# A change to a kernel

A Trainium2 kernel in raw Bass. Each change is traced through the code before it is run; then its result is given, and at the end why.

## The inputs

From the reference program:

~~~python
kernel_name = 'mk_gnn_resnorm_d4_gnn_r32_5e44c4'
~~~

The reference program's inputs, by name, type and shape:

~~~text
x: float32 [50000, 64]
src: int32 [50000]
dst: int32 [50000]
edge_attr_16: float32 [50000, 16]
edge_attr_64: float32 [50000, 64]
edge_type_3: int32 [50000]
edge_weight: float32 [50000]
node_type_2: int32 [50000]
L0_gnn_We1: float32 [192, 128]
L0_gnn_be1: float32 [128]
L0_gnn_We2: float32 [128, 64]
L0_gnn_be2: float32 [64]
L0_gnn_Wn1: float32 [192, 128]
L0_gnn_bn1: float32 [128]
L0_gnn_Wn2: float32 [128, 64]
L0_gnn_bn2: float32 [64]
L1_gnn_W: float32 [64, 64]
L1_gnn_b: float32 [64]
L2_gnn_W1: float32 [2, 64, 64]
L2_gnn_b1: float32 [2, 64]
L2_gnn_W2: float32 [2, 64, 64]
L2_gnn_b2: float32 [2, 64]
L2_gnn_W3: float32 [2, 64, 64]
L2_gnn_b3: float32 [2, 64]
L2_gnn_W4: float32 [2, 64, 64]
L2_gnn_b4: float32 [2, 64]
L2_gnn_W5: float32 [3, 16, 64]
L2_gnn_b5: float32 [3, 64]
L3_gnn_W: float32 [64, 192]
L3_gnn_b: float32 [64]
~~~

## The kernel

This version passes the check below. Parts that the changes do not touch are left out, as marked.

~~~python
import math
from contextlib import ExitStack, contextmanager
import concourse.bass as bass
from concourse import mybir
P = 128
N = 50000
D = 64
HID = 128
F_EDGE = 16
NODE_TYPES = 2
EDGE_TYPES = 3
TILES = 4
GROUP = TILES * P
GROUPS = 2 * -(-N // (2 * GROUP))
WIDE = 8
WIDE_GROUPS = GROUPS * TILES // WIDE
# ... lines 17 to 24 left out
WINDOW_TILES = WIDE + 1
# ... lines 26 to 48 left out
    def __init__(self, it, k, ahead=2):
        self.it, self.k, self.ahead = it, k, ahead
        self.g, self.h, self.round = it * 2 + k, k % 2, it + k // 2
# ... lines 52 to 71 left out
        self.it, self.made, self.base = 0, 0, 0
# ... lines 73 to 79 left out
        self.it, self.base, self.made = it, self.base + self.made, 0
    def leave(self, rounds):
        assert self.made == self.per_round, self.made
        self.it, self.base, self.made = 0, self.base + rounds * self.made, 0
class Turn:
    def __init__(self, it, k, fixed):
        self.it, self.k, self.fixed = it, k, fixed
        self.g, self.h, self.round = it * 2 + k, k % 2, it + k // 2
        self.tiles = bass.ds(self.g * WIDE, WIDE)
        self.exists = not fixed or 0 <= k < WIDE_GROUPS
    def at(self, d):
        return Turn(self.it, self.k + d, self.fixed)
# ... lines 92 to 115 left out
def build(nc, io):
    with ExitStack() as whole:
# ... lines 118 to 165 left out
        numbers_all = sb("numbers_all", [P, WIDE_GROUPS, 2, WINDOW_TILES])
        index_all = sb("index_all", [P, WIDE_GROUPS, 3, WINDOW_TILES], i32)
# ... lines 168 to 208 left out
        def edge_buffers(c, tag):
# ... lines 210 to 230 left out
            hw = eb("hw", [P, TILES, 2 * D])
# ... lines 232 to 404 left out
        def compare_bands(S, numbers, tiles=range(WINDOW_TILES)):
# ... lines 406 to 609 left out
        class Norm:
# ... lines 611 to 622 left out
            def scale(self, dve, link, out, g, std, done):
# ... lines 624 to 632 left out
        def projection_biases(centred):
            with ExitStack() as c:
                s = c.enter_context(phase_semaphores(nc, f"pb{int(centred)}_", ("loaded", "link")))
                b1234, rest, top = [c.enter_context(nc.sbuf_tensor(f"pb{int(centred)}_{n}", [PART_ROWS, WIDE, 4 * D], dt))
                                    for n, dt in (("b1234", f32), ("rest", f32), ("top", bf16))]
                mean = c.enter_context(nc.sbuf_tensor(f"pb{int(centred)}_mean", [PART_ROWS, WIDE], f32))
# ... lines 639 to 657 left out
        def general():
          with ExitStack() as only:
# ... lines 660 to 671 left out
            with ExitStack() as c:
# ... lines 673 to 681 left out
                degree, kept, not_positive, safe, root, rroot, at_least_1, positive = numbers(
# ... lines 683 to 845 left out
            def edge_sums(tag, gathered_from, sums, signed):
                before, adds_before = gathers_a, adds
                with ExitStack() as c:
# ... lines 849 to 861 left out
                    def _(pool):
                        def gather(t, h, it):
# ... lines 864 to 867 left out
                            index = gidx[h] if signed else idx[h]
# ... lines 869 to 968 left out
            with ExitStack() as c:
# ... lines 970 to 979 left out
                ntype, log = numbers("ntype", "log")
# ... lines 981 to 1146 left out
                def _(dve):
# ... lines 1148 to 1151 left out
                    def kept(b):
# ... lines 1153 to 1180 left out
            def edge_attention():
                with ExitStack() as c:
# ... lines 1183 to 1236 left out
                    def _(dve):
                        FW = F_EDGE * EDGE_TYPES
                        with dve.Fori(0, STEPS, 1) as it:
                            link, end = linker(dve, s["link"], it, 20)
                            for h in range(2):
# ... lines 1242 to 1273 left out
                                score = small[1][:, TILES:2 * TILES]
                                link(nc.vector.tensor_scalar(score, small[1][:, 0:TILES], HEAD_DIM ** -0.5, None, ALU.mult))
                                link(nc.vector.tensor_reduce(small[2][:, 0:TILES], score.unsqueeze(2), AX.X, ALU.max))
                                nc.vector.tensor_tensor(small[2][:, TILES:2 * TILES], score, small[2][:, 0:TILES], ALU.subtract).then_inc(s["score"], 1)
# ... lines 1278 to 1281 left out
                                nc.vector.tensor_tensor(msg[:, :, 0:D], hw[:, :, 0:D], over_features(small[5][:, 0:TILES]), ALU.mult).then_inc(s["msg"], 1)
# ... lines 1283 to 1335 left out
            with ExitStack() as c:
# ... lines 1337 to 1342 left out
                v, x3 = rows("v"), rows("x3_", D, 2)
# ... lines 1344 to 1346 left out
                x3_psum, pair_psum = bank[0], wide_bank[1:3]
# ... lines 1348 to 1392 left out
                        pool.tensor_copy(x_all[:, b.tiles, :], x3[b.h][:]).then_inc(s["kept"], 1)
# ... lines 1394 to 1463 left out
            with ExitStack() as c:
# ... lines 1465 to 1530 left out
                def _(dve):
# ... lines 1532 to 1536 left out
                    def step(b, first, last):
# ... lines 1538 to 1548 left out
                        dve.wait_ge(stored[b.h], b.round * 16 + stored_at[b.h])
# ... lines 1550 to 1555 left out
        def per_group(cols):
            return cols.unsqueeze(2).to_broadcast([P, WIDE, D])
        def first_node_stage():
            with ExitStack() as c:
# ... lines 1560 to 1569 left out
                v, scaled, tenth = rows("v"), rows("scaled"), rows("tenth")
                degree, safe = [c.enter_context(nc.sbuf_tensor(f"f0_{n}", [P, WIDE_GROUPS * WIDE], f32)) for n in ("degree", "safe")]
                positive = c.enter_context(nc.sbuf_tensor("f0_positive", [P, WIDE_GROUPS * WIDE], f32))
# ... lines 1573 to 1610 left out
                def _(pe):
                    def transposes(b):
                        if b.at(-1).exists:
                            pe.wait_ge(s["in_T"], b.g)
                        pe.wait_ge(loaded[b.h], b.round * 64 + 64)
# ... lines 1616 to 1667 left out
                    pe.wait_ge(s["scaled"], 3)
# ... lines 1669 to 1671 left out
                def _(act):
                    def inputs(b):
# ... lines 1674 to 1677 left out
                        nc.scalar.activation(receivedT[:], received_psum[:], ACT.Copy).then_inc(s["in_T"], 1)
                    def pairs_copied(b):
# ... lines 1680 to 1682 left out
                        nc.scalar.activation(x1T[:], pair_psum[:], ACT.Copy).then_inc(s["x1_T"], 1)
# ... lines 1684 to 1686 left out
                        nc.scalar.activation(tenth[:], x1[b.h][:], ACT.Copy, scale=ALPHA).then_inc(s["tenth"], 1)
# ... lines 1688 to 1692 left out
                    def step(b):
# ... lines 1694 to 1700 left out
                        if b.exists:
                            norm.act_square(act, b.g, s["centred"], s["square"])
# ... lines 1703 to 1709 left out
                def _(pool):
                    links = Links(pool, s["pool_link"], 2 * 3, passed)
                    link = links.link
                    def double(b):
                        if b.at(-2).exists:
                            pool.wait_ge(s["centred"], b.g - 1)
                        pool.wait_ge(loaded[b.h], b.round * 64 + 64)
# ... lines 1717 to 1720 left out
                    def own_part(b):
# ... lines 1722 to 1724 left out
                        if b.at(-2).exists:
                            pool.wait_ge(stored[b.h], b.round * 32)
                        pool.sem_inc(passed, 1)
                        link(pool.tensor_tensor(scaled[:], moved[b.h][:], per_group(dis_all[:, b.tiles]), ALU.mult))
                        link(pool.tensor_tensor(scaled[:], scaled[:], b_conv[:].unsqueeze(1).to_broadcast([P, WIDE, D]), ALU.add))
                        pool.wait_ge(s["tenth"], b.g + 1)
                        pool.tensor_tensor(own[b.h][:], scaled[:], tenth[:], ALU.add).then_inc(s["own"], 1)
                    def step(b):
                        if b.k == 0 and b.fixed:
# ... lines 1734 to 1738 left out
                        if b.exists:
                            pool.wait_ge(s["x1"], b.g + 1)
                            pool.sem_inc(passed, 1)
                            pool.tensor_copy(x_all[:, b.tiles, :], x1[b.h][:]).then_inc(s["kept"], 1)
                    pool.wait_ge(s["scaled"], 3)
# ... lines 1744 to 1747 left out
                def _(dve):
# ... lines 1749 to 1761 left out
                    for half in range(2):
                        part = Wpair[half * D:(half + 1) * D, half, :]
                        dve.tensor_scalar(part, part, 1.0 - ALPHA, None, ALU.mult).then_inc(s["scaled"], 1)
                    dve.tensor_scalar(b_conv[:], b_conv[:], 1.0 - ALPHA, None, ALU.mult).then_inc(s["scaled"], 1)
# ... lines 1766 to 1771 left out
                    def moved_rows(b):
                        dve.wait_ge(s["conv"], b.g + 1)
                        if b.at(-2).exists:
                            dve.wait_ge(s["own"], b.g - 1)
                            dve.wait_ge(stored[b.h], b.round * 32)
                        nc.vector.tensor_tensor(moved[b.h][:], wide_rows(pair_psum), per_group(dis_all[:, b.tiles]), ALU.mult
                                                ).then_inc(s["moved"], 1)
                    def step(b):
# ... lines 1780 to 1786 left out
                        if b.exists:
                            norm.variance(dve, link, b.g, s["square"], s["var"])
                            if b.at(-2).exists:
                                dve.wait_ge(s["own"], b.g - 1)
                                dve.wait_ge(s["kept"], b.g - 1)
                            norm.scale(dve, link, x1[b.h][:], b.g, s["std"], s["x1"])
# ... lines 1793 to 1796 left out
        class Sums:
            def __init__(self, c, tag, s):
                def buf(name, shape, dt=f32):
                    return [c.enter_context(nc.sbuf_tensor(f"{tag}{name}{h}", shape, dt)) for h in range(2)]
                K = WINDOW_TILES
                self.s = s
                self.index, self.S = buf("index", [P, K], i32), buf("S", [P, K, 3 * P], bf16)
                self.rest, self.third = buf("rest", [P, K, D]), buf("third", [P, K, D], bf16)
                self.numbers = buf("numbers", [P, 2, K])
            def take_index(self, b, column):
                nc.vector.tensor_scalar(self.index[b.h][:], index_all[:, bass.ds(b.g, 1), column, :].rearrange("p g k -> p (g k)"),
                                        1.0, None, ALU.mult).then_inc(self.s["index"], 1)
            def dve_remainder(self, dve, b, rows):
                if b.at(-2).exists:
                    dve.wait_ge(self.s["agg"], b.g - 1)
                nc.vector.tensor_tensor(self.rest[b.h][:], rows[:], high(rows[:]), ALU.subtract).then_inc(self.s["remainder"], 1)
# ... lines 1813 to 1827 stand in the diff
                    last.then_inc(self.s["S"], 1)
            def matmuls(self, pe, b, rows, to):
                pe.wait_ge(self.s["split"], b.g + 1)
                pe.wait_ge(self.s["S"], b.g + 1)
                pe.sem_inc(pe_passed, 1)
                parts = high(rows[:]), high(self.rest[b.h][:]), self.third[b.h][:]
                sum_bands(self.S[b.h], lambda k, part: parts[part][:, k, :], lambda t: to[:, t * D:(t + 1) * D]).then_inc(self.s["agg"], 1)
        SUM_NAMES = ("index", "numbers", "S", "remainder", "split", "agg", "rows_loaded0", "rows_loaded1", "link", "sp_passed")
        def message_stage():
            with ExitStack() as c:
                s = c.enter_context(phase_semaphores(nc, "m1_", (
                    "cols_loaded", "idx", "gathered0", "gathered1", "edges_loaded0", "edges_loaded1", "x_loaded0", "x_loaded1", "dst_loaded", "feat_loaded", "src_loaded",
                    "win_loaded", "rows_loaded", "transposed", "cat_T", "r", "r_first", "r_rest", "r_second", "r_split", "across",
                    "hidden", "hidden_T", "typed", "w", "w_out", "w_stored", "out", "msg", "remainder", "split", "in_remainder", "in_split",
                    "msg_stored0", "msg_stored1", "same", "scat_idx", "sums", "rows", "sent_done0", "sent_done1",
                    "win_f", "relative", "relative_stored", "columns", "kept_columns", "numbers", "S", "ew_parts", "agg", "recv", "recv_stored",
# ... lines 1844 to 1858 left out
                K = WINDOW_TILES
# ... lines 1860 to 1886 left out
                in_third, S = buf("in_third", [P, K, D + 4], bf16), buf("S", [P, K, 3 * P], bf16)
# ... lines 1888 to 1898 left out
                def _(sp):
                    def edges_of(b):
                        return bass.ds(b.g * (WIDE * P), WIDE * P)
                    def load_x(b):
# ... lines 1903 to 1905 left out
                        start = sp.value_load(node_starts[0:1, bass.ds(b.g, 1)], min_val=0, max_val=ROWS)
                        sp.dma_start(xT[b.h], io["x_T"][:, bass.ds(start, WINDOW)]).then_inc(x_loaded[b.h], 16)
# ... lines 1908 to 1913 left out
                    def load_window(b):
# ... lines 1915 to 1919 left out
                        start = sp.value_load(starts[0:1, bass.ds(b.g * WIDE, 1)], min_val=0, max_val=ROWS)
                        for to, name in ((win_i[0:K, :], "dst_lin"), (win_i[32:32 + K, :], "src_lin"), (win_f[64:64 + K, :], "ew_lin")):
                            sp.dma_start(to, io[name][bass.ds(start, WINDOW)].rearrange("(k p) -> k p", p=P)).then_inc(s["win_loaded"], 16)
# ... lines 1923 to 1927 left out
                    def load_receivers(b):
# ... lines 1929 to 1931 left out
                        sp.dma_start(dst_row[:].rearrange("p t j -> p (t j)"), edge_dst_t[bass.ds(b.g, 1), :].to_broadcast([P, WIDE * P])).then_inc(s["dst_loaded"], 16)
# ... lines 1933 to 1938 left out
                    def load_parts(b):
                        n = b.at(1) if b.at(1).exists else b
                        sp.wait_ge(msg_stored[n.h], (n.round + 1) * 16)
                        sp.sem_inc(s["sp_passed"], 1)
                        sp.wait_ge(msg_stored[1 - n.h], (n.at(-1).round + 1) * 16)
# ... lines 1944 to 1948 left out
                        sp.dma_start(in_rows, messages_t[bass.ds(start, WINDOW), :].rearrange("(k p) d -> p k d", p=P)).then_inc(s["rows_loaded"], 16)
                    def step(b):
# ... lines 1951 to 1981 left out
                        if b.exists:
                            sp.wait_ge(s["relative"], b.g + 1)
                            sp.sem_inc(s["sp_passed"], 1)
                            sp.dma_start(dst_rows_t[bass.ds(b.g, 1), :].rearrange("g (k p) -> (g k) p", p=P), relative[:]).then_inc(s["relative_stored"], 16)
# ... lines 1986 to 2032 left out
                def _(pe):
                    def transposes(b, half):
                        if b.at(-1).exists:
                            pe.wait_ge(s["cat_T"], b.g * 2 - 1 + half)
                        if half == 0:
                            pe.wait_ge(gathered[b.h], (b.round + 1) * (16 * WIDE))
# ... lines 2039 to 2042 left out
                    def receivers(b, i):
                        if i == 0:
                            pe.wait_ge(x_loaded[b.h], (b.round + 1) * 16)
# ... lines 2046 to 2051 left out
                    def hidden(b, half):
# ... lines 2053 to 2055 left out
                        if half == 0:
                            pe.wait_ge(edges_loaded[b.h], (b.round + 1) * 16)
# ... lines 2058 to 2225 left out
                def _(dve):
# ... lines 2227 to 2279 left out
                    def take_index(b):
                        if b.at(-2).exists:
                            dve.wait_ge(gathered[b.h], b.round * (16 * WIDE))
                            dve.wait_ge(s["scat_idx"], b.g - 1)
                        nc.vector.tensor_copy(idx[b.h][:], src_cols[:, b.tiles]).then_inc(s["idx"], 1)
# ... lines 2285 to 2320 left out
                        nc.vector.tensor_tensor(msg[b.h], wide_rows(edge_psum), be2[:].unsqueeze(1).to_broadcast([P, WIDE, D]), ALU.add).then_inc(s["msg"], 1)
# ... lines 2322 to 2342 left out
                    def window_rows(b):
# ... lines 2344 to 2349 left out
                        nc.vector.tensor_tensor(relative[:], win_f[0:K, :], row_base[:, bass.ds(b.g, 1)].to_broadcast([K, P]), ALU.subtract).then_inc(s["relative"], 1)
                    def keep_columns(b):
# ... lines 2352 to 2359 left out
                        nc.vector.scalar_tensor_tensor(of_group(index_all, 1), src, 2.0, negative[:], ALU.mult, ALU.add).then_inc(s["kept_columns"], 1)
                    def bands(b):
                        if b.at(-1).exists:
                            dve.wait_ge(s["agg"], b.g * 2)
                        nc.vector.tensor_scalar(numbers[:], numbers_all[:, bass.ds(b.g, 1), :, :].rearrange("p g n k -> p (g n) k"),
                                                1.0, None, ALU.mult).then_inc(s["numbers"], 1)
                        dve.wait_ge(s["numbers"], b.g + 1)
                        link(nc.vector.tensor_copy(ew_parts[:, :, 0], numbers[:, 1, :]))
                        link(nc.vector.tensor_tensor(ew_rest[:], numbers[:, 1, :], ew_parts[:, :, 0], ALU.subtract))
                        link(nc.vector.tensor_copy(ew_parts[:, :, 1], ew_rest[:]))
                        nc.vector.tensor_tensor(ew_parts[:, :, 2], ew_rest[:], ew_parts[:, :, 1], ALU.subtract).then_inc(s["ew_parts"], 1)
                        compare_bands(S, numbers).then_inc(s["S"], 1)
# ... lines 2372 to 2406 left out
        def convolution():
            with ExitStack() as c:
# ... lines 2409 to 2411 left out
                rows_loaded, own_loaded, types_loaded, h_stored = [[s[f"{n}{h}"] for h in range(2)] for n in (
                    "rows_loaded", "own_loaded", "types_loaded", "h_stored")]
                rows, numbers = wide_buffers(c, "f1_")
                K = WINDOW_TILES
# ... lines 2416 to 2419 left out
                o, neg, exped, v, centred, square = [rows(n) for n in ("o", "neg", "exped", "v", "centred", "square")]
                total, mean, sum_sq, log, rstd, rstd_1, rstd_0 = numbers("total", "mean", "sum_sq", "log", "rstd", "rstd_1", "rstd_0")
# ... lines 2422 to 2428 left out
                def _(sp):
# ... lines 2430 to 2434 left out
                    def load_types(b):
# ... lines 2436 to 2438 left out
                        sp.dma_start(types[b.h][:], io["ntype_rows"][:, bass.ds(b.g * P, P)]).then_inc(types_loaded[b.h], 16)
# ... lines 2440 to 2458 left out
                def _(pool):
                    def step(b):
                        if not b.exists:
                            return
                        pool.wait_ge(s["index"], b.g + 1)
# ... lines 2464 to 2466 left out
                        for k in range(K):
                            pool.indirect_dma_start(in_rows[b.h][:, k, :], None, y1_t,
                                                    bass.IndirectOffsetOnAxis(ap=sums.index[b.h][:, k:k + 1], axis=0)
                                                    ).then_inc(rows_loaded[b.h], 16)
# ... lines 2471 to 2506 left out
                def _(act):
                    act.preload_act_table_set("natural_log_exp_and_others")
                    def exponential(b):
                        act.wait_ge(s["o"], b.g + 1)
                        nc.scalar.activation(neg[:], o[:], ACT.Relu, scale=-1.0).then_inc(s["neg"], 1)
                        act.wait_ge(s["neg"], b.g + 1)
                        nc.scalar.activation(exped[:], neg[:], ACT.Exp, scale=-1.0).then_inc(s["exp"], 1)
                    def pair_copied(b, pair):
# ... lines 2515 to 2518 left out
                        nc.scalar.activation(h_out[:, 2 * pair:2 * pair + 2, :], out[:, :, 0:3 * D], ACT.Copy)
                        nc.scalar.activation(x_all[:, bass.ds(b.g * WIDE + 2 * pair, 2), :], out[:, :, 3 * D:4 * D], ACT.Copy).then_inc(s["h"], 1)
                    def root(b):
                        act.wait_ge(s["sum_sq"], b.g + 1)
                        nc.scalar.activation(log[:], sum_sq[:], ACT.Ln, bias=ln_eps[:, 0:1], scale=1.0 / D).then_inc(s["log"], 1)
                        act.wait_ge(s["log"], b.g + 1)
                        nc.scalar.activation(rstd[:], log[:], ACT.Exp, scale=-0.5).then_inc(s["rstd"], 1)
                    def squared(b):
                        act.wait_ge(s["centred"], b.g + 1)
                        nc.scalar.activation(square[:], centred[:], ACT.Square).then_inc(s["square"], 1)
                    def typed_copied(b):
# ... lines 2530 to 2532 left out
                        nc.scalar.activation(typedT[:], typed_psum[:], ACT.Copy).then_inc(s["typed_T"], 1)
# ... lines 2534 to 2552 left out
                def _(dve):
                    links = Links(dve, s["link"], 2 * 6)
                    link = links.link
                    def weigh(b):
                        if b.at(-2).exists:
                            dve.wait_ge(s["agg"], b.g - 1)
                        dve.wait_ge(rows_loaded[b.h], (b.round + 1) * 16 * K)
                        weights = numbers_all[:, bass.ds(b.g, 1), 1, :].rearrange("p g k -> p (g k)")
                        nc.vector.tensor_tensor(weighed[b.h][:], in_rows[b.h][:], weights.unsqueeze(2).to_broadcast([P, K, D]), ALU.mult).then_inc(s["weighed"], 1)
                    def convolved(b):
                        dve.wait_ge(s["agg"], b.g + 1)
                        dve.wait_ge(own_loaded[b.h], (b.round + 1) * 16)
                        link(nc.vector.tensor_tensor(o[:], wide_rows(agg_psum[b.h]), per_group(dis_all[:, b.tiles]), ALU.mult))
                        nc.vector.tensor_tensor(o[:], o[:], own[b.h][:], ALU.add).then_inc(s["o"], 1)
                    def centre(b):
                        dve.wait_ge(s["o"], b.g + 1)
                        dve.wait_ge(s["exp"], b.g + 1)
# ... lines 2570 to 2572 left out
                        nc.vector.scalar_tensor_tensor(centred[:], per_group(total[:]), -1.0 / D, v[:], ALU.mult, ALU.add).then_inc(s["centred"], 1)
                    def compare_types(b):
                        if b.at(-2).exists:
                            dve.wait_ge(s["proj"], b.g * 4 - 4)
                        dve.wait_ge(types_loaded[b.h], (b.round + 1) * 16)
                        nc.vector.tensor_scalar(onehotT[b.h][:], types[b.h][:], odd[0:PART_ROWS, 0:1], None, ALU.is_equal).then_inc(s["onehot"], 1)
                    def scale(b):
                        dve.wait_ge(s["rstd"], b.g + 1)
                        link(nc.vector.tensor_tensor(rstd_1[:], rstd[:], ntype_all_f[:, b.tiles], ALU.mult))
                        link(nc.vector.tensor_tensor(rstd_0[:], rstd[:], rstd_1[:], ALU.subtract))
                        if b.at(-1).exists:
                            dve.wait_ge(s["typed_psum"], b.g)
                        nc.vector.tensor_tensor(x_typed[:, :, D:2 * D], centred[:], per_group(rstd_1[:]), ALU.mult)
                        nc.vector.tensor_tensor(x_typed[:, :, 0:D], centred[:], per_group(rstd_0[:]), ALU.mult).then_inc(s["typed"], 1)
                    def step(b):
                        l = b.at(-1)
                        if b.k == 0 and b.fixed:
                            sums.take_index(b, 0)
                            sums.take_index(b.at(1), 0)
                            sums.bands(dve, b)
                        if l.exists:
                            convolved(l)
                        if b.exists:
                            weigh(b)
                            if b.at(2).exists:
                                sums.take_index(b.at(2), 0)
# ... lines 2599 to 2603 left out
                        if b.at(1).exists:
                            sums.bands(dve, b.at(1), 0)
                        if l.exists:
                            dve.wait_ge(s["square"], l.g + 1)
                            nc.vector.tensor_reduce(sum_sq[:], square[:], AX.X, ALU.add).then_inc(s["sum_sq"], 1)
                            compare_types(l)
                        if b.at(1).exists:
                            sums.bands(dve, b.at(1), 1)
                        if l.exists:
                            scale(l)
                    turns(dve, step, links)
# ... lines 2615 to 2621 stand in the diff
                rows, numbers = wide_buffers(c, "f2_")
                def buf(name, shape, dt=f32):
                    return c.enter_context(nc.sbuf_tensor(f"f2_{name}", shape, dt))
                K = WINDOW_TILES
                PAIRS = WIDE // 2
                msg = [buf(f"msg{h}", [P, K, D]) for h in range(2)]
                sums = Sums(c, "f2_", s)
                h24_rows, w_rows = [[buf(f"{n}{h}", [P, K, 2 * D]) for h in range(2)] for n in ("h24_rows", "w_rows")]
                across, dst_row = buf("across", [P, 3, WINDOW], bf16), [buf(f"dst_row{h}", [P, WINDOW], bf16) for h in range(2)]
                h3_own, h3_rest, h3_third = [buf(f"h3_own{h}", [P, WIDE, D]) for h in range(2)], buf("h3_rest", [P, WIDE, D]), buf("h3_third", [P, WIDE, D], bf16)
                score, top, below, exped, exp_total, quotient, weight = [buf(f"number{n}", [P, K]) for n in range(7)]
                centred = rows("centred")
                no_more_degrees = deg_count[:].rearrange("p t n -> p (t n)")
                square, x3 = [no_more_degrees[:, n * WIDE * D:(n + 1) * WIDE * D].rearrange("p (t d) -> p t d", t=WIDE) for n in range(2)]
                sum_sq, log, rstd = numbers("sum_sq", "log", "rstd")
                x3T = buf("x3T", [P, PAIRS * P])
                z_out, f_out = rows("z_out", 2 * D), rows("f_out")
                h3_psum, h3_last_psum, agg_psum, x3_psum, z_psum = bank[0], bank[1], bank[2:4], bank[4], bank[5:7]
                block = c.enter_context(nc.Block())
                @block.sync
# ... lines 2642 to 2648 stand in the diff
                    def load_nodes(b):
                        if b.at(-2).exists:
                            sp.wait_ge(s["h3_rows"], b.g - 1)
                            sp.sem_inc(s["sp_passed"], 1)
                        sp.dma_start(h3_own[b.h][:], rows_of(h3_t, b.g)).then_inc(nodes_loaded[b.h], 16)
                        sp.dma_start(dst_row[b.h][:], dst_rows_t[bass.ds(b.g, 1), :].to_broadcast([P, WINDOW])).then_inc(nodes_loaded[b.h], 16)
                    def store(b):
# ... lines 2656 to 2660 left out
                    def step(b):
                        n = b.at(1)
                        if b.k == 0 and b.fixed:
# ... lines 2664 to 2676 left out
                def _(pool):
                    def step(b):
                        if not b.exists:
                            return
                        pool.wait_ge(s["index"], b.g + 1)
# ... lines 2682 to 2684 left out
                        for k in range(K):
                            pool.indirect_dma_start(h24_rows[b.h][:, k, :], None, h24_t,
                                                    bass.IndirectOffsetOnAxis(ap=sums.index[b.h][:, k:k + 1], axis=0)
                                                    ).then_inc(rows_loaded[b.h], 16)
                    turns(pool, step)
                @block.tensor
                def _(pe):
                    def own_to_edges(b):
                        if b.at(-1).exists:
                            pe.wait_ge(s["product"], b.g)
# ... lines 2695 to 2706 left out
                    def product(b):
# ... lines 2708 to 2720 left out
                    def transposes(b):
                        if b.at(-1).exists:
                            pe.wait_ge(s["x3_T"], b.g)
                        pe.wait_ge(s["x3"], b.g + 1)
                        pe.sem_inc(pe_passed, 1)
                        for j in range(PAIRS):
                            ins = nc.tensor.transpose(x3_psum[:, j * P:(j + 1) * P], x3[:, 2 * j:2 * j + 2, :].rearrange("p t d -> p (t d)"), ident[:])
                        ins.then_inc(s["x3_psum"], 1)
                    def step(b):
                        ll, n = b.at(-2), b.at(1)
                        if b.k == 0 and b.fixed:
                            own_to_edges(b)
                        if ll.exists:
                            transposes(ll)
                            product(ll)
# ... lines 2736 to 2741 left out
                def _(act):
                    act.preload_act_table_set("natural_log_exp_and_others")
                    def pair_copied(b, j):
# ... lines 2745 to 2748 left out
                        nc.scalar.activation(z_out[:, 2 * j:2 * j + 2, :], out[:, :, 0:2 * D], ACT.Copy)
                        nc.scalar.activation(f_out[:, 2 * j:2 * j + 2, :], out[:, :, 2 * D:3 * D], ACT.Copy).then_inc(s["z_out"], 1)
                    def pairs_copied(b):
                        if b.at(-1).exists:
                            act.wait_ge(s["z"], b.g * PAIRS)
                        act.wait_ge(s["x3_psum"], b.g + 1)
                        nc.scalar.activation(x3T[:], x3_psum[:], ACT.Copy).then_inc(s["x3_T"], 1)
                    def squared(b):
                        act.wait_ge(s["centred"], b.g + 1)
                        nc.scalar.activation(square, centred[:], ACT.Square).then_inc(s["square"], 1)
                    def root(b):
                        act.wait_ge(s["sum_sq"], b.g + 1)
# ... lines 2761 to 2772 stand in the diff
                        if b.exists:
                            act.wait_ge(s["score"], b.g + 1)
                            nc.scalar.activation(exped[:], below[:], ACT.Exp, scale=HEAD_DIM ** -0.5).then_inc(s["exp"], 1)
                        if ll.exists:
# ... lines 2777 to 2782 stand in the diff
                            act.wait_ge(s["x3"], l.g + 1)
                            nc.scalar.activation(x_all[:, l.tiles, :], x3, ACT.Copy).then_inc(s["kept"], 1)
                    turns(act, step)
                @block.vector
                def _(dve):
                    links = Links(dve, s["link"], 2 * 5)
                    link = links.link
                    def compare_across(b):
                        if b.at(-1).exists:
                            dve.wait_ge(s["h3_rows"], b.g)
                        dve.wait_ge(nodes_loaded[b.h], (b.round + 1) * 32)
# ... lines 2794 to 2796 left out
                    def own_split(b):
                        if b.at(-1).exists:
                            dve.wait_ge(s["h3_rows"], b.g)
                        dve.wait_ge(nodes_loaded[b.h], (b.round + 1) * 32)
                        nc.vector.tensor_tensor(h3_rest[:], h3_own[b.h][:], high(h3_own[b.h][:]), ALU.subtract).then_inc(s["h3_remainder"], 1)
                        dve.wait_ge(s["h3_remainder"], b.g + 1)
                        nc.vector.tensor_tensor(h3_third[:], h3_rest[:], high(h3_rest[:]), ALU.subtract).then_inc(s["h3_split"], 1)
                    def scores(b):
# ... lines 2805 to 2814 stand in the diff
                        nc.vector.tensor_tensor(msg[b.h][:, 0:WIDE, :], h24[:, 0:WIDE, D:2 * D], wide_rows(h3_psum), ALU.mult)
                        nc.vector.tensor_tensor(msg[b.h][:, WIDE, :], h24[:, WIDE, D:2 * D], h3_last_psum[:, 0:D], ALU.mult).then_inc(s["product"], 1)
                        dve.wait_ge(s["product"], b.g + 1)
# ... lines 2818 to 2837 stand in the diff
                                dve.wait_ge(s["x3"], l.g)
                            nc.vector.tensor_tensor(centred[:], wide_rows(agg_psum[l.h]), x_all[:, l.tiles, :], ALU.add).then_inc(s["centred"], 1)
                        if b.exists:
                            scores(b)
                        if n.exists:
                            own_split(n)
                        if b.exists:
                            messages(b)
                            dve.wait_ge(s["msg"], b.g + 1)
                            sums.dve_remainder(dve, b, msg[b.h])
                            sums.dve_third(dve, b)
                        if l.exists:
                            dve.wait_ge(s["square"], l.g + 1)
# ... lines 2851 to 2864 stand in the diff
                s = c.enter_context(phase_semaphores(nc, "f3_", SUM_NAMES + (
                    "gathered0", "gathered1", "put0", "put1",
                    "o", "o_square", "o_sum_sq", "o_log", "o_scale", "centred", "square", "sum_sq", "log", "rstd", "y",
                    "own_loaded0", "own_loaded1", "y_stored0", "y_stored1")))
                rows_loaded, own_loaded, y_stored = [[s[f"{n}{h}"] for h in range(2)] for n in ("rows_loaded", "own_loaded", "y_stored")]
                rows, numbers = wide_buffers(c, "f3_")
                K = WINDOW_TILES
                sums = Sums(c, "f3_", s)
                gathered, put = [[s[f"{n}{h}"] for h in range(2)] for n in ("gathered", "put")]
                index = [c.enter_context(nc.sbuf_tensor(f"f3_senders{h}", [P, WIDE], i32)) for h in range(2)]
# ... lines 2875 to 2877 left out
                o, o_square, v, centred, square = [rows(n) for n in ("o", "o_square", "v", "centred", "square")]
                o_sum_sq, o_log, o_scale, total, sum_sq, log, rstd = numbers("o_sum_sq", "o_log", "o_scale", "total", "sum_sq", "log", "rstd")
# ... lines 2880 to 2882 left out
                def _(sp):
# ... lines 2884 to 2888 left out
                    def put_rows(b):
                        sp.wait_ge(gathered[b.h], (b.round + 1) * 16 * WIDE)
                        sp.sem_inc(s["sp_passed"], 1)
                        sp.dma_start(rows_of(gathered_t, b.g), sent[b.h][:]).then_inc(put[b.h], 16)
                    def load_rows(b):
# ... lines 2894 to 2896 left out
                        sp.wait_ge(put[b.h], (b.round + 1) * 16)
                        sp.sem_inc(s["sp_passed"], 1)
                        if b.at(1).exists:
                            sp.wait_ge(put[1 - b.h], (b.at(1).round + 1) * 16)
                        sp.sem_inc(s["sp_passed"], 1)
                        start = sp.value_load(starts[0:1, bass.ds(b.g * WIDE, 1)], min_val=0, max_val=ROWS)
                        sp.dma_start(in_rows[b.h][:], gathered_t[bass.ds(start, WINDOW), :].rearrange("(k p) d -> p k d", p=P)).then_inc(rows_loaded[b.h], 16)
# ... lines 2904 to 2906 left out
                    def step(b):
                        if b.k == 0 and b.fixed:
# ... lines 2909 to 2923 left out
                def _(pool):
                    def step(b):
                        if not b.exists:
                            return
                        if b.at(-2).exists:
                            pool.wait_ge(put[b.h], b.round * 16)
                            pool.sem_inc(passed, 1)
                        pool.wait_ge(s["index"], b.g + 1)
                        pool.sem_inc(passed, 1)
                        for t in range(WIDE):
                            pool.indirect_dma_start(sent[b.h][:, t, :], None, z3_halves,
                                                    bass.IndirectOffsetOnAxis(ap=index[b.h][:, t:t + 1], axis=0)
# ... lines 2936 to 2947 left out
                def _(act):
                    act.preload_act_table_set("natural_log_exp_and_others")
                    def step(b):
                        l = b.at(-1)
                        if l.exists:
# ... lines 2953 to 2957 left out
                            nc.scalar.activation(o_scale[:], o_log[:], ACT.Exp, scale=-0.5).then_inc(s["o_scale"], 1)
                            act.wait_ge(s["centred"], l.g + 1)
                            nc.scalar.activation(square[:], centred[:], ACT.Square).then_inc(s["square"], 1)
                            act.wait_ge(s["sum_sq"], l.g + 1)
                            nc.scalar.activation(log[:], sum_sq[:], ACT.Ln, bias=ln_eps[:, 0:1], scale=1.0 / D).then_inc(s["log"], 1)
                            act.wait_ge(s["log"], l.g + 1)
                            nc.scalar.activation(rstd[:], log[:], ACT.Exp, scale=-0.5).then_inc(s["rstd"], 1)
                    turns(act, step, drain=1)
                @block.vector
                def _(dve):
                    def take_index(b):
                        if b.at(-2).exists:
                            dve.wait_ge(gathered[b.h], b.round * 16 * WIDE)
                        nc.vector.tensor_copy(index[b.h][:], signed_senders[:, b.tiles]).then_inc(s["index"], 1)
                    links = Links(dve, s["link"], 2 * 5)
                    link = links.link
                    def step(b):
# ... lines 2975 to 2980 left out
                        if l.exists:
                            dve.wait_ge(s["agg"], l.g + 1)
                            dve.wait_ge(own_loaded[l.h], (l.round + 1) * 16)
                            link(nc.vector.tensor_tensor(o[:], wide_rows(agg_psum[l.h]), per_group(rcount_all[:, l.tiles]), ALU.mult))
                            nc.vector.tensor_tensor(o[:], o[:], own[l.h][:], ALU.add).then_inc(s["o"], 1)
                        if ll.exists:
                            dve.wait_ge(s["rstd"], ll.g + 1)
                            if ll.at(-2).exists:
                                dve.wait_ge(y_stored[ll.h], ll.round * 16)
                            nc.vector.tensor_tensor(y[ll.h][:], centred[:], per_group(rstd[:]), ALU.mult).then_inc(s["y"], 1)
                        if b.exists:
                            dve.wait_ge(rows_loaded[b.h], (b.round + 1) * 16)
# ... lines 2993 to 3002 left out
                        if l.exists:
# ... lines 3004 to 3009 left out
                            nc.vector.scalar_tensor_tensor(centred[:], per_group(total[:]), -1.0 / D, v[:], ALU.mult, ALU.add).then_inc(s["centred"], 1)
                        if b.at(1).exists:
                            sums.bands(dve, b.at(1), 1)
                        if l.exists:
                            dve.wait_ge(s["square"], l.g + 1)
                            nc.vector.tensor_reduce(sum_sq[:], square[:], AX.X, ALU.add).then_inc(s["sum_sq"], 1)
# ... lines 3016 to 3084 left out
~~~

## The check

Each version is built for the chip and then run in the instruction-level simulator with its race detector on. The run must end, and the outputs must be finite and agree with the reference within bounds. A version can fail by a data race, a semaphore race, a deadlock, NaN or inf, wrong values, a read of memory that it has not written, or a refusal by the build. The simulator fills memory that was never written with NaN and refuses most reads of bytes that still belong to an earlier tile.

## Change 1, to the kernel above

~~~diff
--- before.py
+++ after.py
@@ -1813,15 +1813,16 @@
             def dve_third(self, dve, b):
                 dve.wait_ge(self.s["remainder"], b.g + 1)
                 nc.vector.tensor_tensor(self.third[b.h][:], self.rest[b.h][:], high(self.rest[b.h][:]), ALU.subtract).then_inc(self.s["split"], 1)
-            def bands(self, dve, b, half=None):
+            def bands(self, dve, b, half=None, copied=False):
                 tiles = (range(5), range(5, WINDOW_TILES), range(WINDOW_TILES))[2 if half is None else half]
                 if half == 1:
                     compare_bands(self.S[b.h], self.numbers[b.h], tiles).then_inc(self.s["S"], 1)
                     return
                 if b.at(-2).exists:
                     dve.wait_ge(self.s["agg"], b.g - 1)
-                nc.vector.tensor_scalar(self.numbers[b.h][:], numbers_all[:, bass.ds(b.g, 1), :, :].rearrange("p g n k -> p (g n) k"),
-                                        1.0, None, ALU.mult).then_inc(self.s["numbers"], 1)
+                if not copied:
+                    nc.vector.tensor_scalar(self.numbers[b.h][:], numbers_all[:, bass.ds(b.g, 1), :, :].rearrange("p g n k -> p (g n) k"),
+                                            1.0, None, ALU.mult).then_inc(self.s["numbers"], 1)
                 dve.wait_ge(self.s["numbers"], b.g + 1)
                 last = compare_bands(self.S[b.h], self.numbers[b.h], tiles)
                 if half is None:
@@ -2615,7 +2616,7 @@
         def attention():
             with ExitStack() as c:
                 s = c.enter_context(phase_semaphores(nc, "f2_", SUM_NAMES + (
-                    "w_loaded0", "w_loaded1", "hw", "product", "score", "exp", "msg", "centred", "square", "sum_sq", "log", "rstd", "x3", "kept",
+                    "w_loaded0", "w_loaded1", "h4_sum", "h2_sum", "product", "score", "exp", "msg", "centred", "square", "sum_sq", "log", "rstd", "x3", "kept",
                     "x3_psum", "x3_T", "z", "z_out", "z_stored0", "z_stored1",
                     "nodes_loaded0", "nodes_loaded1", "across", "h3_remainder", "h3_split", "h3_rows")))
                 rows_loaded, w_loaded, z_stored, nodes_loaded = [[s[f"{n}{h}"] for h in range(2)] for n in ("rows_loaded", "w_loaded", "z_stored", "nodes_loaded")]
@@ -2642,7 +2643,7 @@
                 def _(sp):
                     def load_features(b):
                         if b.at(-2).exists:
-                            sp.wait_ge(s["hw"], b.g - 1)
+                            sp.wait_ge(s["h2_sum"], b.g - 1)
                         sp.sem_inc(s["sp_passed"], 1)
                         start = sp.value_load(starts[0:1, bass.ds(b.g * WIDE, 1)], min_val=0, max_val=ROWS)
                         sp.dma_start(w_rows[b.h][:], w5_t[bass.ds(start, WINDOW), :].rearrange("(k p) d -> p k d", p=P)).then_inc(w_loaded[b.h], 16)
@@ -2761,12 +2762,38 @@
                         nc.scalar.activation(log[:], sum_sq[:], ACT.Ln, bias=ln_eps[:, 0:1], scale=1.0 / D).then_inc(s["log"], 1)
                         act.wait_ge(s["log"], b.g + 1)
                         nc.scalar.activation(rstd[:], log[:], ACT.Exp, scale=-0.5).then_inc(s["rstd"], 1)
+                    def scaled(b):
+                        act.wait_ge(s["rstd"], b.g + 1)
+                        if b.at(-1).exists:
+                            act.wait_ge(s["kept"], b.g)
+                            act.wait_ge(s["x3_psum"], b.g)
+                        for t in range(WIDE):
+                            ins = nc.scalar.activation(x3[:, t, :], centred[:, t, :], ACT.Copy, scale=rstd[:, t:t + 1])
+                        ins.then_inc(s["x3"], 1)
+                    def numbers_copied(b):
+                        if b.at(-2).exists:
+                            act.wait_ge(s["S"], b.g - 1)
+                        nc.scalar.activation(sums.numbers[b.h][:], numbers_all[:, bass.ds(b.g, 1), :, :].rearrange("p g n k -> p (g n) k"), ACT.Copy
+                                             ).then_inc(s["numbers"], 1)
+                    def index_taken(b):
+                        if b.at(-2).exists:
+                            act.wait_ge(rows_loaded[b.h], b.round * 16 * K)
+                        nc.scalar.activation(sums.index[b.h][:], index_all[:, bass.ds(b.g, 1), 0, :].rearrange("p g k -> p (g k)"), ACT.Copy
+                                             ).then_inc(s["index"], 1)
                     def step(b):
                         l, ll = b.at(-1), b.at(-2)
+                        if b.k == 0 and b.fixed:
+                            index_taken(b)
+                            index_taken(b.at(1))
+                            numbers_copied(b)
+                        if b.at(1).exists:
+                            numbers_copied(b.at(1))
                         if ll.exists:
                             pairs_copied(ll)
                         if l.exists:
                             squared(l)
+                        if b.at(2).exists:
+                            index_taken(b.at(2))
                         if ll.exists:
                             pair_copied(ll, 0)
                             pair_copied(ll, 1)
@@ -2777,6 +2804,7 @@
                             pair_copied(ll, 2)
                         if l.exists:
                             root(l)
+                            scaled(l)
                         if ll.exists:
                             pair_copied(ll, 3)
                         if l.exists:
@@ -2805,10 +2833,8 @@
                         dve.wait_ge(rows_loaded[b.h], (b.round + 1) * 16 * K)
                         dve.wait_ge(w_loaded[b.h], (b.round + 1) * 16)
                         h24 = h24_rows[b.h]
-                        nc.vector.tensor_tensor(h24[:], h24[:], w_rows[b.h][:], ALU.add).then_inc(s["hw"], 1)
-                        if b.at(2).exists:
-                            sums.take_index(b.at(2), 0)
-                        dve.wait_ge(s["hw"], b.g + 1)
+                        nc.vector.tensor_tensor(h24[:, :, D:2 * D], h24[:, :, D:2 * D], w_rows[b.h][:, :, D:2 * D], ALU.add).then_inc(s["h4_sum"], 1)
+                        dve.wait_ge(s["h4_sum"], b.g + 1)
                         dve.wait_ge(s["h3_rows"], b.g + 1)
                         if b.at(-2).exists:
                             dve.wait_ge(s["agg"], b.g - 1)
@@ -2818,20 +2844,20 @@
                         link(nc.vector.tensor_reduce(score[:], msg[b.h][:], AX.X, ALU.add))
                         link(nc.vector.tensor_reduce(top[:], score[:].unsqueeze(2), AX.X, ALU.max))
                         nc.vector.tensor_tensor(below[:], score[:], top[:], ALU.subtract).then_inc(s["score"], 1)
+                        nc.vector.tensor_tensor(h24[:, :, 0:D], h24[:, :, 0:D], w_rows[b.h][:, :, 0:D], ALU.add).then_inc(s["h2_sum"], 1)
                     def messages(b):
                         dve.wait_ge(s["exp"], b.g + 1)
                         link(nc.vector.tensor_reduce(exp_total[:], exped[:].unsqueeze(2), AX.X, ALU.add))
                         link(nc.vector.reciprocal(quotient[:], exp_total[:]))
                         link(nc.vector.tensor_tensor(weight[:], exped[:], quotient[:], ALU.mult))
+                        dve.wait_ge(s["h2_sum"], b.g + 1)
                         nc.vector.tensor_tensor(msg[b.h][:], h24_rows[b.h][:, :, 0:D], weight[:].unsqueeze(2).to_broadcast([P, K, D]), ALU.mult).then_inc(s["msg"], 1)
                     def step(b):
                         l, n = b.at(-1), b.at(1)
                         if b.k == 0 and b.fixed:
-                            sums.take_index(b, 0)
-                            sums.take_index(n, 0)
                             own_split(b)
                             compare_across(b)
-                            sums.bands(dve, b)
+                            sums.bands(dve, b, copied=True)
                         if l.exists:
                             dve.wait_ge(s["agg"], l.g + 1)
                             if l.at(-1).exists:
@@ -2851,14 +2877,8 @@
                             nc.vector.tensor_reduce(sum_sq[:], square, AX.X, ALU.add).then_inc(s["sum_sq"], 1)
                         if n.exists:
                             compare_across(n)
-                        if l.exists:
-                            dve.wait_ge(s["rstd"], l.g + 1)
-                            if l.at(-1).exists:
-                                dve.wait_ge(s["kept"], l.g)
-                                dve.wait_ge(s["x3_psum"], l.g)
-                            nc.vector.tensor_tensor(x3, centred[:], per_group(rstd[:]), ALU.mult).then_inc(s["x3"], 1)
                         if n.exists:
-                            sums.bands(dve, n)
+                            sums.bands(dve, n, copied=True)
                     turns(dve, step, links)
         def signed_means():
             with ExitStack() as c:
~~~

### Trace

1. Hunks in order.
 - `bands` gains `copied`, which skips the DVE write of `numbers[b.h]`.
 - The semaphore `hw` is replaced by `h4_sum` and `h2_sum`.
 - `load_features` on SP waits on `h2_sum` before refilling `w_rows[b.h]`.
 - ACT gains `scaled` (writes `x3`, reads `centred` and `rstd`), `numbers_copied` (writes `sums.numbers`) and `index_taken` (writes `sums.index`), with calls in its step.
 - `scores` splits the add on `h24` into columns D..2D and 0..D, and loses its `take_index`.
 - `messages` waits `h2_sum`.
 - The DVE step loses two `take_index` calls, the `x3` multiply and its three waits; `bands` is called with `copied=True`.

2. `numbers_copied`, values. `numbers` is incremented only on ACT now, once per group. At turn 0 ACT runs `numbers_copied(0)` and then `numbers_copied(1)`, so the count becomes 1 and 2. DVE `bands(0)` waits for 1, and `bands(1)`, at the end of turn 0, waits for 2. At turn 20 ACT copies group 21 (count 22), and DVE's `bands(21)` waits for 22. At turn 47 group 48 is copied; at 48 `b.at(1)` is 49, which does not exist (WIDE_GROUPS = 98*4/8 = 49). Neither side runs it.

3. Can the copy overwrite a slot still being compared? Group 22 uses slot 0, as group 20 did. `act.wait_ge(s["S"], b.g - 1)` asks for 21, which is the increment of `bands(20)`, attached to its last compare. DVE is a strict FIFO by the Trainium skill's TensorE page, so earlier compares on it have read. The body of `compare_bands` is left out; its increment is the same one PE uses to trust S. Closed by that wait.

4. `index_taken`, values. Turn 0 takes 0, 1 and then 2, and `index` reaches 3. Taking group 2 waits `rows_loaded[0] >= 1*16*9 = 144`, which is all nine gathers of group 0. Those gathers read `index[0]`, so full completion means that the offsets have been consumed. Could increments of group 2 meet this wait? Group 2's gathers need `index >= 3`, which comes after this very wait, so no. Middle: group 22 has round 11, wait 1584, the gathers of 0, 2, ..., 20. Last: group 48 is taken at turn 46. No count mixes two gathers in flight on one parity.

5. Does the pool lose protection for `h24_rows[b.h]`? Before, `take_index(b+2)` was issued in `scores(b)`, ahead of `messages(b)`, which also reads `h24_rows`. So the index increment never covered that last read, and protection had to sit in the three lines after `pool.wait_ge(s["index"], b.g + 1)`, which are left out. The new index increment still waits for `rows_loaded` of group b, but no longer for the in-place add. `messages` reads after that add and waits `h2_sum`, so whatever wait covers `messages` covers both sums too. The unseen lines carry this; nothing printed contradicts them.

6. Operand legality. `index_taken` reads int32 and writes int32 with Copy. The engine computes in fp32; row indices are near 50000 and far below 2^24, so they stay exact. The replaced `tensor_scalar` by 1.0 also went through fp32. `numbers_copied` is fp32 to fp32. `scaled` uses Copy with `scale=rstd[:, t:t+1]`, a [P, 1] pointer; the Trainium skill's page on activation tables says that scale may be a per-partition SBUF pointer. Shapes are [P, D] on both sides, all in SBUF. Dynamic slices on ACT already occur in the `x_all` copy. The Trainium skill does not name int32 output for ACTIVATE, so a small doubt stays.

7. `scaled(l)`, the reads. `rstd` is awaited at `b.g + 1`. `centred` was awaited by `squared(l)` on the same engine earlier in the step. Eight activations write disjoint columns, and only the last increments `x3`; ACT is a strict FIFO, so the count stands for all eight. PE `transposes` and the `kept` copy wait on `x3`.

8. `scaled(l)`, the overwrites. At turn 20, l is 19. `x3` was last read by the `kept` copy of 18 and the PE transposes of 18. The waits are `kept >= 19` and `x3_psum >= 19`, exactly those readers. At turn 1 group 0 has no predecessor and both are skipped.

9. What did the removed DVE waits protect besides `x3`? Buffers are `centred`, `sum_sq`, `square` and, on ACT, `log` and `rstd`.
 - `centred(20)` is written at DVE turn 21 after `dve.wait_ge(s["x3"], l.g)`, i.e. `x3 >= 20`, which is `scaled(19)` finished. This is the line that now crosses engines.
 - `sum_sq(20)` follows it on DVE; `x3(19)` comes after `Ln` of 19 read `sum_sq`. Ordered.
 - `square(20)` on ACT waits `centred(20)`, which comes after the reduce of 19 through the same chain.
 - `Ln` of 20 waits `sum_sq(20)`, which comes after `x3(19)`, so `rstd` and `log` are free.
 The write of `x_all` for l comes after `x3(l)`, which comes after DVE read it for `centred(l)`.

10. The split add. `h4_sum` is incremented after columns D..2D are updated, and the products wait `b.g + 1`. `h2_sum` follows `score`, and `messages` waits `b.g + 1` before reading 0..D. The two halves do not overlap. Every `w_rows[b.h]` read precedes the `h2_sum` increment, and SP waits `b.g - 1` for group b, meaning that group b-2 is done. The products read only D..2D of `h24`. The names exist in the semaphore tuple; a use of `hw` in left-out lines cannot be seen.

11. Link counts. `Links(dve, s["link"], 2 * 5)` demands ten per round. `scores` has two `link` calls and `messages` three; the added and removed instructions use `then_inc`. Five per turn still holds.

12. Deadlock, turn 20 on ACT in order. `numbers_copied(21)` needs `S >= 20`, i.e. `bands(19)` at the end of DVE turn 18. `pairs_copied(18)` needs `x3_psum` of 18, from `x3(18)`, ACT turn 19. `squared(19)` needs `centred(19)`, DVE turn 20, which needs `agg(19)` and `x3(18)`. `index_taken(22)` needs gathers of 20, whose index was taken at ACT turn 18. The exponential needs `score(20)`, which waits on the same gathers. `root(19)` needs `sum_sq(19)`, which follows `messages(20)` and hence the exponential just issued. `scaled(19)` then needs `x3_psum` of 18, already met. DVE's `bands(21)` needs the copy issued first on ACT. Every edge points backwards. At turn 0 `index_taken(2)` waits for gathers of 0, whose index is already issued.

13. Drain. At turn 49 ACT still does `squared(48)`, `root`, `scaled` and the kept copy, and at 50 the pairs of 48; the new calls for 50 to 52 are guarded. The body of `turns` is left out, but the removed DVE call used the same `b.at(2)` guard.

14. Weighing. No buffer was added and one semaphore net. No unordered pair, cycle, stale read or bad count came up. The riskiest access is ACT reading `centred` in `scaled` while DVE may write the next group; `dve.wait_ge(s["x3"], l.g)` closes it. Residual doubts are the int32 activation output and the unseen pool wait. The forecast is that the check will be met.

Verdict before the run: it passes the check (chance of passing: 88 in 100).

### Result

The version passed the check. It also gave the right result on a Trainium2 chip.

## Why change 1 passed

A near version failed with a semaphore race:

~~~text
SemaphoreRace: Activation (I-9266) increments semaphore 138:f2_index from 2 to 3 and is not ordered after Pool (I-7842)'s wait for it >= 2, which can be met by DVE (I-9646) (incremented it to 2) and also by this update: on hardware the wait may pass after either.
~~~

From that version to this one:

~~~diff
--- before.py
+++ after.py
@@ -2777,5 +2777,6 @@
                                              ).then_inc(s["numbers"], 1)
                     def index_taken(b):
-                        act.wait_ge(rows_loaded[b.h], b.round * 16 * K)
+                        if b.at(-2).exists:
+                            act.wait_ge(rows_loaded[b.h], b.round * 16 * K)
                         nc.scalar.activation(sums.index[b.h][:], index_all[:, bass.ds(b.g, 1), 0, :].rearrange("p g k -> p (g k)"), ACT.Copy
                                              ).then_inc(s["index"], 1)
@@ -2783,4 +2784,6 @@
                         l, ll = b.at(-1), b.at(-2)
                         if b.k == 0 and b.fixed:
+                            index_taken(b)
+                            index_taken(b.at(1))
                             numbers_copied(b)
                         if b.at(1).exists:
@@ -2853,6 +2856,4 @@
                         l, n = b.at(-1), b.at(1)
                         if b.k == 0 and b.fixed:
-                            sums.take_index(b, 0)
-                            sums.take_index(n, 0)
                             own_split(b)
                             compare_across(b)
~~~

`f2_index` is where the move could most easily have broken: Pool waits `pool.wait_ge(s["index"], b.g + 1)` on one count for both slots. In this version every increment printed for it comes from `index_taken` on ACT: groups 0, 1 and 2 in turn 0, then one group per turn. ACT is a strict FIFO by the Trainium skill's TensorE page, so a count of 2 means that groups 0 and 1 are written.

The near version kept `sums.take_index(b, 0)` and `sums.take_index(n, 0)` on DVE, and ACT began at group 2. ACT's increment from 2 to 3 waited only for group 0's gathers, 144 on `rows_loaded0`, which need `index` at 1. Nothing ordered it after DVE's second increment or after Pool's wait for 2. The message names this: the wait can be met by DVE "and also by this update". ACT's increment could therefore have stood in for DVE's, and Pool could have gathered through an unwritten `index[1]`. The rule is that an increment that a wait did not count must be ordered after that wait or after the increments that the wait counted.

The calls `index_taken(b)` and `index_taken(b.at(1))` on ACT, with the DVE pair removed, leave one incrementing engine.

The trace in hindsight. The forecast was right. Step 4 came nearest: it puts groups 0, 1 and 2 on ACT and counts `index` to 3. Its question about mixed increments was asked only of `rows_loaded`, though; no step says that `index` has a single incrementing engine, as step 2 says of `numbers`. So the near version's risk closed only implicitly.

The waits of 144 and 1584, the 49 groups and the five links recount correctly. Step 5 rested on left-out Pool lines, step 3 partly on the body of `compare_bands`, and step 13 partly on that of `turns`. The result settles step 6's doubt: Copy with int32 output built and gave right values, and the chip run agreed.

To carry over. When a producer moves to another engine, move its first-trip calls too, or check for each wait on its semaphore that every increment that it does not count, from the old or the new engine, is ordered after the wait or after the increments that it counts.
